# Final combine of the second GNN layer: the two batch-normalised branches, their transpose to node rows, and the residual add, redistributed over ACT, DVE, PE and Pool

A Trainium2 kernel in raw Bass, reviewed for correctness before it was run.

## The reference

~~~python
import numpy as np
import jax
import jax.numpy as jnp
def _softmax(x, axis=-1):
    return jax.nn.softmax(x, axis=axis)
def _gelu(x):
    return jax.nn.gelu(x, approximate=True)
def _silu(x):
    return jax.nn.silu(x)
def _sigmoid(x):
    return jax.nn.sigmoid(x)
def _layernorm(x, axis=-1, eps=1e-05):
    m = jnp.mean(x, axis=axis, keepdims=True)
    v = jnp.var(x, axis=axis, keepdims=True)
    return (x - m) / jnp.sqrt(v + eps)
def _scatter_add(tgt, idx, src, axis=0):
    return tgt.at[idx].add(src)
def _segment_sum(src, seg, n):
    return jax.ops.segment_sum(src, seg, n)
kernel_name = 'mk_gnn_preln_d2_gnn_r8_7e9b3a'
def setup_inputs(seed: int=0):
    np.random.seed(seed)
    _w = jnp.asarray
    def _rec_inputs():
        import jax
        import jax.numpy as jnp
        _gk = jax.random.key(seed)
        x = -0.0001006 + 1 * jax.random.normal(jax.random.fold_in(_gk, 1), (6250, 96), jnp.float32)
        _s = jax.random.randint(jax.random.fold_in(_gk, 2), (50000,), 0, 6250, jnp.int32)
        _d = jax.random.randint(jax.random.fold_in(_gk, 3), (50000,), 0, 6250, jnp.int32)
        _loop = jnp.arange(6250, dtype=jnp.int32)
        src = jnp.concatenate([_s, _d, _loop])
        dst = jnp.concatenate([_d, _s, _loop])
        _o = jnp.argsort(dst, stable=True)
        src = src[_o]
        dst = dst[_o]
        edge_attr_32 = 0.000196303 + 1.00016 * jax.random.normal(jax.random.fold_in(_gk, 11), (106250, 32), jnp.float32)
        return (x, src, dst, edge_attr_32)
    x, src, dst, edge_attr_32 = _rec_inputs()
    def _L0_gnn_setup():
        import jax, jax.numpy as jnp
        import numpy as np
        N, E = (6250, 100000)
        ND, ED = (96, 32)
        def _gelu(x):
            return jax.nn.gelu(x, approximate=False)
        key = jax.random.key(seed)
        ks = jax.random.split(key, 16)
        s = lambda fan_in: 1.0 / np.sqrt(fan_in)
        inp = {'x': jax.random.normal(ks[0], (N, ND), jnp.float32), 'edge_index': jax.random.randint(ks[1], (2, E), 0, N, jnp.int32), 'edge_attr': jax.random.normal(ks[2], (E, ED), jnp.float32), 'mW1': jax.random.uniform(ks[3], (ND + ED, ND), jnp.float32, -s(ND + ED), s(ND + ED)), 'mb1': jnp.zeros((ND,), jnp.float32), 'mW2': jax.random.uniform(ks[4], (ND, ND), jnp.float32, -s(ND), s(ND)), 'mb2': jnp.zeros((ND,), jnp.float32), 'gW1': jax.random.uniform(ks[5], (ND + ED, ND), jnp.float32, -s(ND + ED), s(ND + ED)), 'gb1': jnp.zeros((ND,), jnp.float32), 'gW2': jax.random.uniform(ks[6], (ND, 1), jnp.float32, -s(ND), s(ND)), 'gb2': jnp.zeros((1,), jnp.float32), 'uW1': jax.random.uniform(ks[7], (2 * ND, ND), jnp.float32, -s(2 * ND), s(2 * ND)), 'ub1': jnp.zeros((ND,), jnp.float32), 'uW2': jax.random.uniform(ks[8], (ND, ND), jnp.float32, -s(ND), s(ND)), 'ub2': jnp.zeros((ND,), jnp.float32), 'ln_g': jnp.ones((ND,), jnp.float32), 'ln_b': jnp.zeros((ND,), jnp.float32)}
        return inp
    _L0_gnn_all = _L0_gnn_setup()
    _L0_gnn_in = {k: v for k, v in _L0_gnn_all.items() if k in ('mW1', 'mb1', 'mW2', 'mb2', 'gW1', 'gb1', 'gW2', 'gb2', 'uW1', 'ub1', 'uW2', 'ub2', 'ln_g', 'ln_b')}
    del _L0_gnn_all
    def _L1_gnn_setup():
        import jax, jax.numpy as jnp
        import numpy as np
        N_NODES = 12500
        N_EDGES = 100000
        D = 96
        BN_EPS = 1e-05
        LEAKY_SLOPE = 0.01
        def _batch_norm(h, gamma, beta):
            mu = h.mean(axis=0)
            var = jnp.mean(jnp.square(h - mu), axis=0)
            return gamma * (h - mu) * jax.lax.rsqrt(var + BN_EPS) + beta
        def _forward(x, edge_index, W_self1, W_neigh1, W_pool, b_pool, W_self2, W_neigh2, g1, beta1, g2, beta2):
            src, dst = (edge_index[0], edge_index[1])
            n = x.shape[0]
            deg = jax.ops.segment_sum(jnp.ones((src.shape[0],), x.dtype), dst, num_segments=n)
            agg_sum = jax.ops.segment_sum(x[src], dst, num_segments=n)
            h_mean = agg_sum / jnp.maximum(deg, 1.0)[:, None]
            out1 = x @ W_self1 + h_mean @ W_neigh1
            out1 = _batch_norm(out1, g1, beta1)
            hp = jax.nn.relu(x @ W_pool + b_pool)
            agg_max = jax.ops.segment_max(hp[src], dst, num_segments=n)
            h_max = jnp.where(deg[:, None] > 0, agg_max, 0.0)
            out2 = x @ W_self2 + h_max @ W_neigh2
            out2 = _batch_norm(out2, g2, beta2)
            return jax.nn.leaky_relu(out1 + out2, negative_slope=LEAKY_SLOPE)
        key = jax.random.key(seed)
        ks = jax.random.split(key, 9)
        x = jax.random.normal(ks[0], (N_NODES, D), dtype=jnp.float32)
        edge_index = jax.random.randint(ks[1], (2, N_EDGES), 0, N_NODES, dtype=jnp.int64)
        s = 0.05
        return {'x': x, 'edge_index': edge_index, 'W_self1': jax.random.normal(ks[2], (D, D), dtype=jnp.float32) * s, 'W_neigh1': jax.random.normal(ks[3], (D, D), dtype=jnp.float32) * s, 'W_pool': jax.random.normal(ks[4], (D, D), dtype=jnp.float32) * s, 'b_pool': jax.random.normal(ks[5], (D,), dtype=jnp.float32) * s, 'W_self2': jax.random.normal(ks[6], (D, D), dtype=jnp.float32) * s, 'W_neigh2': jax.random.normal(ks[7], (D, D), dtype=jnp.float32) * s, 'g1': jnp.ones((D,), jnp.float32), 'beta1': jnp.zeros((D,), jnp.float32), 'g2': jnp.ones((D,), jnp.float32), 'beta2': jnp.zeros((D,), jnp.float32)}
    _L1_gnn_all = _L1_gnn_setup()
    _L1_gnn_in = {k: v for k, v in _L1_gnn_all.items() if k in ('W_self1', 'W_neigh1', 'W_pool', 'b_pool', 'W_self2', 'W_neigh2', 'g1', 'beta1', 'g2', 'beta2')}
    del _L1_gnn_all
    return {'x': x, 'src': src, 'dst': dst, 'edge_attr_32': edge_attr_32, 'L0_gnn_mW1': _L0_gnn_in['mW1'], 'L0_gnn_mb1': _L0_gnn_in['mb1'], 'L0_gnn_mW2': _L0_gnn_in['mW2'], 'L0_gnn_mb2': _L0_gnn_in['mb2'], 'L0_gnn_gW1': _L0_gnn_in['gW1'], 'L0_gnn_gb1': _L0_gnn_in['gb1'], 'L0_gnn_gW2': _L0_gnn_in['gW2'], 'L0_gnn_gb2': _L0_gnn_in['gb2'], 'L0_gnn_uW1': _L0_gnn_in['uW1'], 'L0_gnn_ub1': _L0_gnn_in['ub1'], 'L0_gnn_uW2': _L0_gnn_in['uW2'], 'L0_gnn_ub2': _L0_gnn_in['ub2'], 'L0_gnn_ln_g': _L0_gnn_in['ln_g'], 'L0_gnn_ln_b': _L0_gnn_in['ln_b'], 'L1_gnn_W_self1': _L1_gnn_in['W_self1'], 'L1_gnn_W_neigh1': _L1_gnn_in['W_neigh1'], 'L1_gnn_W_pool': _L1_gnn_in['W_pool'], 'L1_gnn_b_pool': _L1_gnn_in['b_pool'], 'L1_gnn_W_self2': _L1_gnn_in['W_self2'], 'L1_gnn_W_neigh2': _L1_gnn_in['W_neigh2'], 'L1_gnn_g1': _L1_gnn_in['g1'], 'L1_gnn_beta1': _L1_gnn_in['beta1'], 'L1_gnn_g2': _L1_gnn_in['g2'], 'L1_gnn_beta2': _L1_gnn_in['beta2']}
def reference(x, src, dst, edge_attr_32, L0_gnn_mW1, L0_gnn_mb1, L0_gnn_mW2, L0_gnn_mb2, L0_gnn_gW1, L0_gnn_gb1, L0_gnn_gW2, L0_gnn_gb2, L0_gnn_uW1, L0_gnn_ub1, L0_gnn_uW2, L0_gnn_ub2, L0_gnn_ln_g, L0_gnn_ln_b, L1_gnn_W_self1, L1_gnn_W_neigh1, L1_gnn_W_pool, L1_gnn_b_pool, L1_gnn_W_self2, L1_gnn_W_neigh2, L1_gnn_g1, L1_gnn_beta1, L1_gnn_g2, L1_gnn_beta2):
    import jax
    import jax.numpy as jnp
    def _L0_gnn_ref(x, edge_index, edge_attr, mW1, mb1, mW2, mb2, gW1, gb1, gW2, gb2, uW1, ub1, uW2, ub2, ln_g, ln_b):
        import jax, jax.numpy as jnp
        import numpy as np
        N, E = (6250, 100000)
        ND, ED = (96, 32)
        def _gelu(x):
            return jax.nn.gelu(x, approximate=False)
        src, dst = (edge_index[0], edge_index[1])
        edge_input = jnp.concatenate([x[src], edge_attr], axis=-1)
        messages = _gelu(edge_input @ mW1 + mb1) @ mW2 + mb2
        gates = jax.nn.sigmoid(_gelu(edge_input @ gW1 + gb1) @ gW2 + gb2)
        aggregated = jax.ops.segment_sum(messages * gates, dst, num_segments=x.shape[0])
        combined = jnp.concatenate([x, aggregated], axis=-1)
        update = _gelu(combined @ uW1 + ub1) @ uW2 + ub2
        h = x + update
        mu = jnp.mean(h, axis=-1, keepdims=True)
        var = jnp.mean(jnp.square(h - mu), axis=-1, keepdims=True)
        return (h - mu) * jax.lax.rsqrt(var + 1e-05) * ln_g + ln_b
    def _L1_gnn_ref(x, edge_index, W_self1, W_neigh1, W_pool, b_pool, W_self2, W_neigh2, g1, beta1, g2, beta2):
        import jax, jax.numpy as jnp
        import numpy as np
        N_NODES = 12500
        N_EDGES = 100000
        D = 96
        BN_EPS = 1e-05
        LEAKY_SLOPE = 0.01
        def _batch_norm(h, gamma, beta):
            mu = h.mean(axis=0)
            var = jnp.mean(jnp.square(h - mu), axis=0)
            return gamma * (h - mu) * jax.lax.rsqrt(var + BN_EPS) + beta
        def _forward(x, edge_index, W_self1, W_neigh1, W_pool, b_pool, W_self2, W_neigh2, g1, beta1, g2, beta2):
            src, dst = (edge_index[0], edge_index[1])
            n = x.shape[0]
            deg = jax.ops.segment_sum(jnp.ones((src.shape[0],), x.dtype), dst, num_segments=n)
            agg_sum = jax.ops.segment_sum(x[src], dst, num_segments=n)
            h_mean = agg_sum / jnp.maximum(deg, 1.0)[:, None]
            out1 = x @ W_self1 + h_mean @ W_neigh1
            out1 = _batch_norm(out1, g1, beta1)
            hp = jax.nn.relu(x @ W_pool + b_pool)
            agg_max = jax.ops.segment_max(hp[src], dst, num_segments=n)
            h_max = jnp.where(deg[:, None] > 0, agg_max, 0.0)
            out2 = x @ W_self2 + h_max @ W_neigh2
            out2 = _batch_norm(out2, g2, beta2)
            return jax.nn.leaky_relu(out1 + out2, negative_slope=LEAKY_SLOPE)
        return _forward(x, edge_index, W_self1, W_neigh1, W_pool, b_pool, W_self2, W_neigh2, g1, beta1, g2, beta2)
    edge_index = jnp.stack([src, dst])
    h = jnp.maximum(_layernorm(x, axis=-1), 0.0)
    x = x + _L0_gnn_ref(h, edge_index, edge_attr_32, L0_gnn_mW1, L0_gnn_mb1, L0_gnn_mW2, L0_gnn_mb2, L0_gnn_gW1, L0_gnn_gb1, L0_gnn_gW2, L0_gnn_gb2, L0_gnn_uW1, L0_gnn_ub1, L0_gnn_uW2, L0_gnn_ub2, L0_gnn_ln_g, L0_gnn_ln_b)
    h = jnp.maximum(_layernorm(x, axis=-1), 0.0)
    x = x + _L1_gnn_ref(h, edge_index, L1_gnn_W_self1, L1_gnn_W_neigh1, L1_gnn_W_pool, L1_gnn_b_pool, L1_gnn_W_self2, L1_gnn_W_neigh2, L1_gnn_g1, L1_gnn_beta1, L1_gnn_g2, L1_gnn_beta2)
    return x
_drawn_inputs = setup_inputs
def setup_inputs(seed=0):
    import zlib
    import numpy as np
    out = dict(_drawn_inputs(seed))
    spreads = {'L0_gnn_mb1': (0.0, 0.301),
     'L0_gnn_mb2': (0.0, 0.1),
     'L0_gnn_gb1': (0.0, 2.0),
     'L0_gnn_ub1': (0.0, 0.281),
     'L0_gnn_ub2': (0.0, 0.1),
     'L0_gnn_ln_g': (1.0, 0.2),
     'L0_gnn_ln_b': (0.0, 0.1),
     'L1_gnn_g1': (1.0, 0.2),
     'L1_gnn_beta1': (0.0, 0.1),
     'L1_gnn_g2': (1.0, 0.2),
     'L1_gnn_beta2': (0.0, 0.1)}
    factors = {'L0_gnn_gW1': 7.775, 'L0_gnn_gW2': 8.0, 'L1_gnn_b_pool': 8.0}
    for name, (base, spread) in spreads.items():
        noise = np.random.default_rng([zlib.crc32(name.encode()), seed]).standard_normal(out[name].shape)
        drawn = base * np.exp(spread * noise) if base else spread * noise
        out[name] = jnp.asarray(drawn.astype(out[name].dtype))
    for name, factor in factors.items():
        out[name] = (out[name] * factor).astype(out[name].dtype)
    return out
~~~

## The kernel before

This version passed the check below.

Parts that the change does not touch are left out, as marked.

~~~python
from contextlib import ExitStack
import concourse.bass as bass
from concourse import mybir
F32 = mybir.dt.float32
I32 = mybir.dt.int32
ALU = mybir.AluOpType
ACT = mybir.ActivationFunctionType
P = 128
N, E, D, DE = 6250, 106250, 96, 32
GROUP = 4
CHUNK = 4 * P
NCH = -(-N // CHUNK)
NPAD = NCH * CHUNK
NT = NPAD // P
LAST = N - (NCH - 1) * CHUNK
ET = -(-E // (P * GROUP)) * GROUP
EPAD = ET * P
NG = ET // GROUP
RING = 4
ROW0 = 2 * D
ROW1 = 2 * D + 1
BN_EPS = LN_EPS = 1e-5
class Step:
    def __init__(self, turn, slot, unroll, count):
        self.turn, self.slot, self.unroll, self.count = turn, slot, unroll, count
    def item(self, lag=0):
# ... lines 27 to 30 left out
        if isinstance(at, int) and not 0 <= at < self.count:
            return None
        return at, slot, turn
def walk(engine, count, lags, unroll, peeled, body):
# ... lines 35 to 41 left out
def walk_edges(engine, lags, body):
    walk(engine, NG, lags, RING, 2 * RING, body)
def walk_nodes(engine, lags, body):
    walk(engine, NCH, lags, 2, 6, body)
def wait(engine, sem, value):
# ... lines 47 to 50 left out
def gnn(nc, x, src_lanes, dst_lanes, dst_next_lanes, dst_ext, edge_attr_t,
        mW1, mb1, mW2, mb2, gW1, gb1, gW2, gb2, uW1, ub1, uW2, ub2, ln_g, ln_b,
        W_self1, W_neigh1, W_pool, b_pool, W_self2, W_neigh2, g1, beta1, g2, beta2, out):
    with ExitStack() as ctx:
        def sb(name, shape, dt=F32):
            return ctx.enter_context(nc.sbuf_tensor(name, shape, dt))
        def sem(name):
            return ctx.enter_context(nc.semaphore(name))
        def sems(name, n):
            return [sem(f"{name}{i}") for i in range(n)]
        table0 = nc.dram_tensor("table0", (NPAD, ROW0), F32)
        table1 = nc.dram_tensor("table1", (NPAD, ROW1), F32)
        same_dst = nc.dram_tensor("same_dst", (EPAD,), F32)
        inv_degree = nc.dram_tensor("inv_degree", (NPAD,), F32)
        x_nodes = sb("x_nodes", [P, NT, D])
        h_nodes = sb("h_nodes", [P, NT, D])
        h_feat = sb("h_feat", [D + 1, NPAD])
        sum_feat = sb("sum_feat", [D + 1, NPAD])
        max_feat = sb("max_feat", [D, NPAD])
        rows = sb("rows", [P, RING, GROUP * ROW1])
        indices = sb("indices", [P, RING, GROUP], I32)
        stream = sb("stream", [P, RING, CHUNK])
        pre = sb("pre", [P, 2, GROUP * ROW0])
        gate_act = sb("gate_act", [P, 2, GROUP, D])
        msg = sb("msg", [P, 2, GROUP, D + 1])
        logit = sb("logit", [P, 2, GROUP])
        tanh = sb("tanh", [P, 2, GROUP])
        gate = sb("gate", [P, 2, GROUP])
        onehot = sb("onehot", [P, RING, GROUP, P])
        scanned = sb("scanned", [D, 2, GROUP * P])
        ends = sb("ends", [P, 2, GROUP, D])
        h_tile = sb("h_tile", [P, 2, 4, D])
        h_chunk = sb("h_chunk", [D + 1, 2, CHUNK])
        u_chunk = sb("u_chunk", [D + 1, 2, CHUNK])
        y_tile = sb("y_tile", [P, 2, 4, D])
        out_rows = sb("out_rows", [P, 2, 4 * ROW1])
        mean_chunk, scaled1, scaled2 = u_chunk, u_chunk, h_chunk
        stats = sb("stats", [P, 2, 4, 6])
        mv = sb("mv", [P, 2, 4, 2])
        rstd = sb("rstd", [P, 2, 4])
        nmr = sb("nmr", [P, 2, 4])
        mv2 = sb("mv2", [P, 2, 4, 2])
        rstd2 = sb("rstd2", [P, 2, 4])
        nmr2 = sb("nmr2", [P, 2, 4])
        var_eps = sb("var_eps", [P, 4])
        var_eps2 = sb("var_eps2", [P, 4])
        power = sb("power", [P, 4])
        degree = sb("degree", [P, NT])
        dst_i = sb("dst_i", [P, ET], I32)
        dst_rel = sb("dst_rel", [P, ET])
        is_end = sb("is_end", [P, ET])
        ident = sb("ident", [P, P])
        columns = sb("columns", [P, P])
        lane = sb("lane", [P, 1])
        ones = sb("ones", [P, P])
        w_table0 = sb("w_table0", [D + 1, ROW0])
        w_edge = sb("w_edge", [P, GROUP, ROW0])
        w_gate = sb("w_gate", [P, D])
# ... lines 109 to 124 left out
        bn_rstd = sb("bn_rstd", [D, 2])
        bn_a = sb("bn_a", [D, 2])
        bn_am = sb("bn_am", [D, 2])
        bn_c = sb("bn_c", [D, 3])
        ps = ctx.enter_context(nc.psum_tensor("ps", [P, 8, 512], F32))
# ... lines 130 to 204 left out
        sums_cleared = sem("sums_cleared")
        turned = sem("turned")
        scan_done = sem("scan_done")
        onehot1_done = sem("onehot1_done")
        turned_back = sem("turned_back")
        ends_done = sem("ends_done")
        picked = sem("picked")
        rows_summed = sem("rows_summed")
        sums_added = sem("sums_added")
        maxima_added = sem("maxima_added")
        degree_moved = sem("degree_moved")
        degree_inverted = sem("degree_inverted")
        inverse_stored = sem("inverse_stored")
        inverse_loaded = sems("inverse_loaded", 2)
        e_mean = sem("e_mean")
        e_out = sem("e_out")
        e_stats = sem("e_stats")
        e_kept = sem("e_kept")
        e_bn = sem("e_bn")
        e_pow = sem("e_pow")
        f_scaled1 = sem("f_scaled1")
        f_scaled2 = sem("f_scaled2")
        f_evac = sem("f_evac")
        f_leaky = sem("f_leaky")
        f_turned = sem("f_turned")
        f_added = sem("f_added")
        f_stored = sems("f_stored", 2)
        block = ctx.enter_context(nc.Block())
        staging = rows[:, :, :].rearrange("p a b -> p (a b)").bitcast(I32)
        row_dst = staging[:, 0:ET]
        row_prev = staging[:, ET:2 * ET]
        next_i = is_end[:, :].bitcast(I32)
        same = onehot[:, :, :, :].rearrange("p a b c -> p (a b c)")[:, 0:ET]
        N_EDGE_LOADS = 4
        N_TABLE_WEIGHTS, N_EDGE_WEIGHTS, N_NODE_WEIGHTS = 5, 5 + 2 * GROUP, 15
        X_PIECES = ((0, 1), (1, 4), (4, 8), (8, NCH))
        def as_row(v):
            return v.rearrange("(a n) -> a n", a=1)
        def as_column(v):
            return v.rearrange("(n a) -> n a", a=1)
        def rows0(slot):
            return rows[:, slot, 0:GROUP * ROW0]
        def tile_rows(t):
            return t.rearrange("(t p) f -> p t f", p=P)
        @block.sync
        def _(sp):
            def load_x(k):
                first, end = X_PIECES[k]
                sp.dma_start(x_nodes[:, first * 4:end * 4, :], x[:, first * 4:end * 4, :]).then_inc(x_loaded[k], 16)
            load_x(0)
            load_x(1)
# ... lines 256 to 270 left out
            def store0(step):
                if (c := step.item(3)):
                    at, slot, turn = c
                    wait(sp, a_evac, at + 1)
                    sp.dma_start(tile_rows(table0)[:, bass.ds(at * 4, 4), :],
                                 pre[:, slot, :].rearrange("p (t f) -> p t f", f=ROW0)).then_inc(a_stored[slot], 16)
            walk_nodes(sp, 3, store0)
            sp.wait_ge(same_made, 1)
            sp.dma_start(same_dst.rearrange("(p t) -> p t", p=P), same).then_inc(same_stored, 16)
# ... lines 280 to 331 left out
            def store_out(step):
                if (c := step.item(3)):
                    at, slot, turn = c
                    wait(sp, f_added, at + 1)
                    sp.dma_start(out[:, bass.ds(at * 4, 4), :], y_tile[:, slot, :, :]).then_inc(f_stored[slot], 16)
            walk_nodes(sp, 3, store_out)
            sp.wait_ge(f_stored[0], 16 * ((NCH + 1) // 2))
            sp.wait_ge(f_stored[1], 16 * (NCH // 2))
        @block.gpsimd
        def _(pool):
            nc.gpsimd.memset(power[:, :], -0.5).then_inc(consts_made, 1)
            nc.gpsimd.memset(ident[:, :], 0.0).then_inc(consts_made, 1)
            nc.gpsimd.memset(ones[:, :], 1.0).then_inc(consts_made, 1)
            pool.wait_ge(consts_made, 3)
            nc.gpsimd.affine_select(out=ident[:, :], in_=ident[:, :], compare_op=ALU.not_equal, fill=1.0,
# ... lines 347 to 352 left out
            def prepare(step):
# ... lines 354 to 365 left out
                if (c := step.item(2)):
# ... lines 367 to 372 left out
                    nc.gpsimd.tensor_tensor(chunk, chunk, shift_ln[:, :].unsqueeze(1).to_broadcast([P, 4, D]), ALU.add)\
                      .then_inc(a_shifted, 1)
            walk_nodes(pool, 2, prepare)
            pool.wait_ge(a_shifted, NCH)
            nc.gpsimd.memset(h_feat[D:D + 1, :], 1.0).then_inc(biases_made, 1)
            pool.wait_ge(a_stored[0], 16 * ((NCH + 1) // 2))
            pool.wait_ge(a_stored[1], 16 * (NCH // 2))
            pool.wait_ge(same_made, 1)
            def gather0(step):
# ... lines 382 to 385 left out
                for j in range(GROUP):
                    nc.gpsimd.indirect_dma_start(
                        rows[:, slot, j * ROW0:(j + 1) * ROW0], None, table0[:, :],
                        bass.IndirectOffsetOnAxis(ap=indices[:, slot, j:j + 1], axis=0)).then_inc(gathered[slot], 16)
            walk_edges(pool, 0, gather0)
            def update(step):
                if (c := step.item(3)):
# ... lines 393 to 395 left out
                    hold(pool, pool_passed)
                    nc.gpsimd.tensor_scalar(var_eps2[:, :], mv2[:, slot, :, 1], LN_EPS, None, ALU.add)\
                      .then_inc(c_eps2, 1)
                    wait(pool, c_eps2, at + 1)
                    wait(pool, c_h, at - 1)
                    nc.gpsimd.tensor_tensor(rstd2[:, slot, :], var_eps2[:, :], power[:, :], ALU.pow)\
                      .then_inc(c_rstd2, 1)
                if (c := step.item(1)):
# ... lines 404 to 406 left out
                    hold(pool, pool_passed)
                    nc.gpsimd.tensor_scalar(var_eps[:, :], mv[:, slot, :, 1], LN_EPS, None, ALU.add)\
                      .then_inc(c_eps, 1)
                    wait(pool, c_eps, at + 1)
                    wait(pool, c_norm, at - 1)
                    nc.gpsimd.tensor_tensor(rstd[:, slot, :], var_eps[:, :], power[:, :], ALU.pow)\
                      .then_inc(c_rstd, 1)
            walk(pool, NCH, 5, 2, 8, update)
            pool.wait_ge(c_stored[0], 16 * ((NCH + 1) // 2))
            pool.wait_ge(c_stored[1], 16 * (NCH // 2))
            def gather1(step):
                at, slot, turn = step.item()
                wait(pool, index1_loaded[slot], (turn + 1) * 16)
                wait(pool, rows_summed, at - RING + 1)
                hold(pool, pool_passed)
                for j in range(GROUP):
                    nc.gpsimd.indirect_dma_start(
                        rows[:, slot, j * ROW1:(j + 1) * ROW1], None, table1[:, :],
                        bass.IndirectOffsetOnAxis(ap=indices[:, slot, j:j + 1], axis=0)).then_inc(gathered1[slot], 16)
            walk_edges(pool, 0, gather1)
            pool.wait_ge(e_bn, 2)
            nc.gpsimd.tensor_scalar(bn_c[:, 0:2], bn_mv[:, :, 1], BN_EPS, None, ALU.add).then_inc(e_pow, 1)
            pool.wait_ge(e_pow, 1)
            nc.gpsimd.tensor_tensor(bn_rstd[:, :], bn_c[:, 0:2], power[0:D, 0:2], ALU.pow).then_inc(e_pow, 1)
        @block.scalar
        def _(act):
            for to, of in ((w_table0[0:D, 0:D], mW1[0:D, :]), (w_table0[0:D, D:ROW0], gW1[0:D, :]),
                           (w_table0[D:D + 1, 0:D], as_row(mb1)), (w_table0[D:D + 1, D:ROW0], as_row(gb1)),
                           (shift_ln[:, :], ln_b.partition_broadcast(P))):
                act.dma_start(to, of).then_inc(table_weights_loaded, 16)
            def prepare(step):
                if (c := step.item(1)):
                    at, slot, turn = c
                    wait(act, a_nmr, at + 1)
                    wait(act, a_turned, at - 1)
                    wait(act, a_kept, 2 * (at - 1))
                    for j in range(4):
                        last = nc.scalar.activation(h_tile[:, slot, j, :], x_nodes[:, bass.ds(at * 4 + j, 1), :]
                                                    .rearrange("p a f -> p (a f)"), ACT.Relu,
                                                    bias=nmr[:, slot, j:j + 1], scale=rstd[:, slot, j:j + 1])
                    last.then_inc(a_h, 1)
                if (c := step.item(3)):
                    at, slot, turn = c
                    wait(act, a_product, at + 1)
                    wait(act, a_stored[slot], turn * 16)
                    nc.scalar.activation(pre[:, slot, :].rearrange("p (b f) -> p b f", b=2),
                                         ps[:, 2 + 2 * slot:4 + 2 * slot, 0:2 * ROW0], ACT.Copy).then_inc(a_evac, 1)
            walk_nodes(act, 3, prepare)
            act.wait_ge(a_stored[0], 16 * ((NCH + 1) // 2))
            act.wait_ge(a_stored[1], 16 * (NCH // 2))
# ... lines 457 to 474 left out
            def update(step):
                if (c := step.item(2)):
# ... lines 477 to 479 left out
                    for j in range(4):
                        last = nc.scalar.activation(y_tile[:, slot, j, :], h_tile[:, slot, j, :], ACT.Identity,
                                                    bias=nmr[:, slot, j:j + 1], scale=rstd[:, slot, j:j + 1])
                    last.then_inc(c_norm, 1)
                if (c := step.item(5)):
                    at, slot, turn = c
                    wait(act, c_copied, at + 1)
                    nc.scalar.activation(h_feat[0:D, bass.ds(at * CHUNK, CHUNK)], ps[0:D, 4 + slot, :], ACT.Copy)\
                      .then_inc(c_kept, 1)
                if (c := step.item(0)):
                    at, slot, turn = c
                    wait(act, c_u, at + 1)
                    wait(act, c_update, at - 1)
                    nc.scalar.activation(u_chunk[0:D, slot, :], ps[0:D, slot, :], ACT.Gelu).then_inc(c_gelu, 1)
                if (c := step.item(5)):
                    at, slot, turn = c
# ... lines 496 to 499 left out
                if (c := step.item(4)):
# ... lines 501 to 503 left out
                    for j in range(4):
                        last = nc.scalar.activation(out_rows[:, slot, j * ROW1:j * ROW1 + D],
                                                    x_nodes[:, bass.ds(at * 4 + j, 1), :]
                                                    .rearrange("p a f -> p (a f)"), ACT.Relu,
                                                    bias=nmr2[:, slot, j:j + 1], scale=rstd2[:, slot, j:j + 1])
# ... lines 509 to 511 left out
                if (c := step.item(1)):
                    at, slot, turn = c
                    wait(act, turned_back, at + 1)
                    wait(act, picked, at - 1)
                    for j in range(GROUP):
                        last = nc.scalar.activation(ends[:, slot % 2, j, :], ps[:, 2 + slot % 2, j * D:(j + 1) * D],
                                                    ACT.Copy, scale=is_end[:, bass.ds(at * GROUP + j, 1)])
                    last.then_inc(ends_done, 1)
            walk_edges(act, 1, edges1)
            def outs(step):
                if (c := step.item(2)):
                    at, slot, turn = c
                    wait(act, e_out, at + 1)
                    nc.scalar.activation(sum_feat[0:D, bass.ds(at * CHUNK, CHUNK)], ps[0:D, 2 + slot, :], ACT.Copy)
                    nc.scalar.activation(max_feat[:, bass.ds(at * CHUNK, CHUNK)], ps[0:D, 4 + slot, :], ACT.Copy)\
                      .then_inc(e_kept, 1)
            walk_nodes(act, 2, outs)
            act.wait_ge(e_bn, 8)
            def finish(step):
                if (c := step.item(0)):
                    at, slot, turn = c
                    wait(act, f_turned, at - 1)
                    nc.scalar.activation(scaled1[0:D, slot, :], sum_feat[0:D, bass.ds(at * CHUNK, CHUNK)],
                                         ACT.Identity, bias=bn_c[:, 2:3], scale=bn_a[:, 0:1]).then_inc(f_scaled1, 1)
                if (c := step.item(2)):
                    at, slot, turn = c
                    wait(act, f_turned, at + 1)
                    wait(act, f_stored[slot], turn * 16)
                    nc.scalar.activation(y_tile[:, slot, :, :].rearrange("p t f -> p (t f)"), ps[:, 6 + slot, 0:4 * D],
                                         ACT.Copy).then_inc(f_evac, 1)
            walk_nodes(act, 2, finish)
        @block.tensor
        def _(pe):
            pe.wait_ge(consts_made, 4)
            pe.wait_ge(table_weights_loaded, 16 * N_TABLE_WEIGHTS)
            pe.wait_ge(cleared, 2)
            def prepare(step):
                if (c := step.item(1)):
                    at, slot, turn = c
                    wait(pe, a_h, at + 1)
                    wait(pe, a_copied, at - 1)
                    for j in range(4):
                        last = nc.tensor.transpose(ps[0:D, slot, j * P:(j + 1) * P], h_tile[:, slot, j, :], ident[:, :])
                    last.then_inc(a_turned, 1)
                if (c := step.item(2)):
# ... lines 557 to 559 left out
                    for j in range(4):
                        last = nc.tensor.matmul(ps[:, 2 + 2 * slot + j // 2, (j % 2) * ROW0:(j % 2 + 1) * ROW0],
                                                h_chunk[:, slot, j * P:(j + 1) * P], w_table0[:, :],
                                                start=True, stop=True)
                    last.then_inc(a_product, 1)
            walk_nodes(pe, 2, prepare)
            pe.wait_ge(dst_float, 1)
            half = ET // 2
            for k in range(2):
                last = nc.tensor.matmul(ps[:, 6 + k, 0:half], ones[0:1, :], dst_rel[0:1, k * half:(k + 1) * half],
                                        start=True, stop=True)
            last.then_inc(base_spread, 1)
            pe.wait_ge(dst_ready, 3)
            pe.wait_ge(edge_weights_loaded, 16 * N_EDGE_WEIGHTS)
            nc.tensor.transpose(ps[0:D, 6, 0:D], w_m2[:, :], ident[0:D, 0:D]).then_inc(m2_turned, 1)
            pe.wait_ge(m2_copied, 1)
            nc.tensor.matmul(ps[0:D + 1, 7, 0:D], w_m2t[:, :], w_u1_agg[:, :], start=True, stop=True)\
              .then_inc(u1_product, 1)
            pe.wait_ge(a_evac, NCH)
            pe.wait_ge(a_copied, NCH)
            def edges0(step):
                if (c := step.item(0)):
# ... lines 582 to 584 left out
                    for j in range(GROUP // 2):
                        last = nc.tensor.matmul(
                            ps[:, 2 * (slot % 2) + j, 0:2 * ROW0], stream[:, slot, 0:P],
                            w_edge[:, 2 * j:2 * j + 2, :].rearrange("p t f -> p (t f)"), start=True, stop=True)
# ... lines 589 to 641 left out
            def edges1(step):
                if (c := step.item(2)):
# ... lines 644 to 646 left out
                    for j in range(GROUP):
                        last = nc.tensor.matmul(ps[0:D, 6 + slot % 2, j * P:(j + 1) * P], ends[:, slot % 2, j, :],
                                                onehot[:, slot, j, :], start=True, stop=True)
                    last.then_inc(picked, 1)
                if (c := step.item(0)):
# ... lines 652 to 654 left out
                    for j in range(GROUP):
                        last = nc.tensor.transpose(ps[0:D, slot % 2, j * P:(j + 1) * P],
                                                   rows[:, slot, j * ROW1 + D + 1:(j + 1) * ROW1], ident[:, :])
                    last.then_inc(turned, 1)
                if (c := step.item(1)):
# ... lines 660 to 662 left out
                    for j in range(GROUP):
                        last = nc.tensor.transpose(ps[:, 2 + slot % 2, j * D:(j + 1) * D],
                                                   scanned[:, slot % 2, j * P:(j + 1) * P], ident[0:D, 0:D])
                    last.then_inc(turned_back, 1)
                if (c := step.item(0)):
# ... lines 668 to 670 left out
                    for j in range(GROUP):
                        last = nc.tensor.matmul(ps[0:D + 1, 4 + slot % 2, j * P:(j + 1) * P],
                                                rows[:, slot, j * ROW1:j * ROW1 + D + 1],
                                                onehot[:, slot, j, :], start=True, stop=True)
                    last.then_inc(rows_summed, 1)
            walk_edges(pe, 2, edges1)
            pe.wait_ge(sums_added, ET)
            pe.wait_ge(maxima_added, ET)
            pe.wait_ge(c_kept, NCH)
            def outs(step):
                at, slot, turn = step.item()
                h = h_feat[0:D, bass.ds(at * CHUNK, CHUNK)]
                wait(pe, e_kept, at - 1)
                nc.tensor.matmul(ps[0:D, 4 + slot, :], w_self[:, 1, :], h, start=True, stop=False)
                nc.tensor.matmul(ps[0:D, 4 + slot, :], w_neigh[:, 1, :], max_feat[:, bass.ds(at * CHUNK, CHUNK)],
                                 start=False, stop=True)
                nc.tensor.matmul(ps[0:D, 2 + slot, :], w_self[:, 0, :], h, start=True, stop=False)
                wait(pe, e_mean, at + 1)
                nc.tensor.matmul(ps[0:D, 2 + slot, :], w_neigh[:, 0, :], mean_chunk[0:D, slot, :],
                                 start=False, stop=True).then_inc(e_out, 1)
            walk_nodes(pe, 0, outs)
            def finish(step):
                if (c := step.item(1)):
                    at, slot, turn = c
                    wait(pe, f_scaled1, at + 1)
                    wait(pe, f_scaled2, at + 1)
                    wait(pe, f_evac, at - 1)
                    for j in range(4):
                        for scaled in (scaled1, scaled2):
                            last = nc.tensor.matmul(ps[:, 6 + slot, j * D:(j + 1) * D],
                                                    scaled[0:D, slot, j * P:(j + 1) * P], ident[0:D, 0:D],
                                                    start=scaled is scaled1, stop=scaled is scaled2)
                    last.then_inc(f_turned, 1)
            walk_nodes(pe, 1, finish)
        @block.vector
        def _(dve):
            nc.vector.memset(w_edge[:, :, :], 0.0).then_inc(edge_weights_zero, 1)
            nc.vector.memset(h_chunk[D:D + 1, :, :], 1.0).then_inc(cleared, 1)
            nc.vector.memset(u_chunk[D:D + 1, :, :], 1.0).then_inc(cleared, 1)
            nc.vector.memset(msg[:, :, :, D:D + 1], 1.0).then_inc(sums_zero, 1)
            def moments(of, to, slot, done, ready):
                hold(dve, dve_passed)
                for j in range(4):
                    nc.vector.bn_stats(stats[:, slot, j, :], of(j)).then_inc(done[0], 1)
                wait(dve, done[0], done[1])
                hold(dve, dve_passed)
                for j in range(4):
                    last = nc.vector.bn_aggr(to[:, slot, j, :], stats[:, slot, j, :])
                last.then_inc(ready, 1)
            def minus_mean_rstd(of, rstd, to, slot, done):
                nc.vector.scalar_tensor_tensor(out=to[:, slot, :], in0=of[:, slot, :, 0], scalar=-1.0,
                                               in1=rstd[:, slot, :], op0=ALU.mult, op1=ALU.mult).then_inc(done, 1)
            def node_tile(t, at, j):
                return t[:, bass.ds(at * 4 + j, 1), :].rearrange("p a f -> p (a f)")
            def prepare(step):
                if (c := step.item(0)):
                    at, slot, turn = c
                    wait(dve, a_nmr, at - 1)
                    if isinstance(at, int):
                        for k, (first, _) in enumerate(X_PIECES):
                            if at == first:
                                dve.wait_ge(x_loaded[k], 16)
                    moments(lambda j: node_tile(x_nodes, at, j), mv, slot, (a_bn, 4 * at + 4), a_stats)
                if (c := step.item(1)):
                    at, slot, turn = c
# ... lines 736 to 738 left out
                if (c := step.item(2)):
                    at, slot, turn = c
                    wait(dve, a_turned, at + 1)
                    wait(dve, a_product, at - 1)
                    nc.vector.tensor_copy(h_chunk[0:D, slot, :], ps[0:D, slot, :]).then_inc(a_copied, 1)
                    nc.vector.tensor_copy(h_nodes[:, bass.ds(at * 4, 4), :], h_tile[:, slot, :, :]).then_inc(a_kept, 1)
                    wait(dve, a_copied, at + 1)
                    nc.vector.tensor_copy(h_feat[0:D, bass.ds(at * CHUNK, CHUNK)], h_chunk[0:D, slot, :])\
                      .then_inc(a_kept, 1)
            walk_nodes(dve, 2, prepare)
            dve.wait_ge(edges_loaded, 16 * N_EDGE_LOADS)
            nc.vector.tensor_tensor(same, row_dst, row_prev, ALU.is_equal).then_inc(same_made, 1)
            nc.vector.tensor_copy(dst_rel[:, :], dst_i[:, :]).then_inc(dst_float, 1)
            nc.vector.tensor_tensor(is_end[:, :], dst_i[:, :], next_i, ALU.not_equal).then_inc(dst_float, 1)
            dve.wait_ge(columns_made, 2)
            nc.vector.tensor_scalar(lane[:, :], lane[:, :], float(P - 1), None, ALU.is_ge).then_inc(dst_float, 1)
            dve.wait_ge(dst_float, 3)
            nc.vector.tensor_scalar(is_end[:, :], is_end[:, :], lane[:, 0:1], None, ALU.max).then_inc(dst_ready, 1)
            dve.wait_ge(base_spread, 1)
            half = ET // 2
# ... lines 759 to 766 left out
            nc.vector.tensor_copy(w_m2t[:, 0:D], ps[0:D, 6, 0:D]).then_inc(m2_copied, 1)
            nc.vector.tensor_scalar(b_gate[:, :], b_gate[:, :], 0.5, None, ALU.mult).then_inc(u1_ready, 1)
            dve.wait_ge(u1_product, 1)
            nc.vector.tensor_copy(w_u1_sum[:, :], ps[0:D + 1, 7, 0:D]).then_inc(u1_ready, 1)
# ... lines 771 to 822 left out
            def update(step):
# ... lines 824 to 828 left out
                if (c := step.item(3)):
# ... lines 830 to 834 left out
                    wait(dve, c_ln, 2 * at + 1)
                    nc.vector.tensor_tensor(chunk, chunk, y, ALU.add).then_inc(c_ln, 1)
                    wait(dve, c_ln, 2 * at + 2)
                    moments(lambda j: node_tile(x_nodes, at, j), mv2, slot, (c_bn2, 4 * at + 4), c_stats2)
# ... lines 839 to 843 left out
                if (c := step.item(5)):
                    at, slot, turn = c
                    wait(dve, c_turned, at + 1)
                    wait(dve, c_pool, at - 1)
                    nc.vector.tensor_copy(h_chunk[0:D, slot, :], ps[0:D, 4 + slot, :]).then_inc(c_copied, 1)
                if (c := step.item(1)):
                    at, slot, turn = c
                    wait(dve, c_update, at + 1)
                    wait(dve, c_norm, at - 1)
                    nc.vector.tensor_tensor(h_tile[:, slot, :, :], ps[:, 2 + slot, 0:4 * D]
                                            .rearrange("p (t f) -> p t f", f=D),
                                            h_nodes[:, bass.ds(at * 4, 4), :], ALU.add).then_inc(c_hs, 1)
                    wait(dve, c_hs, at + 1)
                    moments(lambda j: h_tile[:, slot, j, :], mv, slot, (c_bn, 4 * at + 4), c_stats)
            nc.vector.memset(max_feat[:, :], 0.0).then_inc(maxima_zero, 1)
            dve.wait_ge(node_weights_loaded, 16 * N_NODE_WEIGHTS)
            dve.wait_ge(a_kept, 2 * NCH)
# ... lines 861 to 866 left out
            def edges1(step):
# ... lines 868 to 878 left out
                for j in range(GROUP):
# ... lines 880 to 885 left out
                    if one:
                        at, slot, turn = one
                        window = sum_feat[:, bass.ds(sum_base[j], P)]
                        wait(dve, sums_added, at * GROUP + j)
                        nc.vector.tensor_tensor(window, window, ps[0:D + 1, 4 + slot % 2, j * P:(j + 1) * P], ALU.add)\
                          .then_inc(sums_added, 1)
                    if three:
                        at, slot, turn = three
                        window = max_feat[:, bass.ds(max_base[j], P)]
                        wait(dve, maxima_added, at * GROUP + j)
                        nc.vector.tensor_tensor(window, window, ps[0:D, 6 + slot % 2, j * P:(j + 1) * P], ALU.max)\
                          .then_inc(maxima_added, 1)
                if zero:
# ... lines 899 to 902 left out
                    nc.vector.tensor_tensor_scan(scanned[:, slot % 2, :], stream[0:D, slot, :], ps[0:D, slot % 2, :],
                                                 0.0, ALU.mult, ALU.max).then_inc(scan_done, 1)
            walk_edges(dve, 3, edges1)
            dve.wait_ge(degree_moved, 16)
            nc.vector.tensor_scalar(degree[:, :], degree[:, :], 1.0, None, ALU.max).then_inc(degree_inverted, 1)
            dve.wait_ge(degree_inverted, 1)
            nc.vector.reciprocal(degree[:, :], degree[:, :]).then_inc(degree_inverted, 1)
            def outs(step):
                if (c := step.item(0)):
                    at, slot, turn = c
                    wait(dve, inverse_loaded[slot], (turn + 1) * 16)
                    wait(dve, e_out, at - 1)
                    nc.vector.tensor_tensor(mean_chunk[0:D, slot, :], sum_feat[0:D, bass.ds(at * CHUNK, CHUNK)],
                                            stream[0:D, slot, :], ALU.mult).then_inc(e_mean, 1)
                if (c := step.item(2)):
                    at, slot, turn = c
                    wait(dve, e_kept, at + 1)
                    hold(dve, dve_passed)
                    width = LAST if isinstance(at, int) and at == NCH - 1 else CHUNK
                    for k, kept in enumerate((sum_feat, max_feat)):
                        nc.vector.bn_stats(bn_stats[:, k, bass.ds(at, 1), :].rearrange("p a f -> p (a f)"),
                                           kept[0:D, bass.ds(at * CHUNK, width)]).then_inc(e_stats, 1)
            walk_nodes(dve, 2, outs)
            dve.wait_ge(e_stats, 2 * NCH)
            for k in range(2):
                nc.vector.bn_aggr(bn_mv[:, k, :], bn_stats[:, k, :, :]).then_inc(e_bn, 1)
            dve.wait_ge(e_bn, 2)
            dve.wait_ge(e_pow, 2)
            nc.vector.tensor_tensor(bn_a[:, :], bn_scale[:, :], bn_rstd[:, :], ALU.mult).then_inc(e_bn, 1)
            dve.wait_ge(e_bn, 3)
            nc.vector.tensor_tensor(bn_am[:, :], bn_a[:, :], bn_mv[:, :, 0], ALU.mult).then_inc(e_bn, 1)
            dve.wait_ge(e_bn, 4)
            nc.vector.tensor_tensor(bn_am[:, :], bn_shift[:, :], bn_am[:, :], ALU.subtract).then_inc(e_bn, 1)
            dve.wait_ge(e_bn, 5)
            nc.vector.tensor_tensor(bn_c[:, 2:3], bn_am[:, 0:1], bn_am[:, 1:2], ALU.add).then_inc(e_bn, 3)
            dve.wait_ge(e_kept, NCH)
            def finish(step):
                if (c := step.item(0)):
                    at, slot, turn = c
                    wait(dve, f_turned, at - 1)
                    nc.vector.tensor_scalar(scaled2[0:D, slot, :], max_feat[:, bass.ds(at * CHUNK, CHUNK)],
                                            bn_a[:, 1:2], None, ALU.mult).then_inc(f_scaled2, 1)
                if (c := step.item(3)):
                    at, slot, turn = c
                    wait(dve, f_evac, at + 1)
                    y = y_tile[:, slot, :, :].rearrange("p t f -> p (t f)")
                    nc.vector.scalar_tensor_tensor(out=y, in0=y, scalar=0.01, in1=y, op0=ALU.mult, op1=ALU.max)\
                      .then_inc(f_leaky, 1)
                    wait(dve, f_leaky, at + 1)
                    nc.vector.tensor_tensor(y, y, x_nodes[:, bass.ds(at * 4, 4), :].rearrange("p t f -> p (t f)"),
                                            ALU.add).then_inc(f_added, 1)
            walk_nodes(dve, 3, finish)
_WEIGHTS = ["L0_gnn_mW1", "L0_gnn_mb1", "L0_gnn_mW2", "L0_gnn_mb2", "L0_gnn_gW1", "L0_gnn_gb1", "L0_gnn_gW2",
            "L0_gnn_gb2", "L0_gnn_uW1", "L0_gnn_ub1", "L0_gnn_uW2", "L0_gnn_ub2", "L0_gnn_ln_g", "L0_gnn_ln_b",
            "L1_gnn_W_self1", "L1_gnn_W_neigh1", "L1_gnn_W_pool", "L1_gnn_b_pool", "L1_gnn_W_self2",
            "L1_gnn_W_neigh2", "L1_gnn_g1", "L1_gnn_beta1", "L1_gnn_g2", "L1_gnn_beta2"]
def kernel(**inputs):
    import numpy as _np
    import concourse.bacc as _bacc
    from concourse import mybir as _mybir
    from concourse.bass_utils import run_bass_kernel_spmd as _run
    def lanes(v):
        return v.reshape(ET, P).T
    src = _np.pad(_np.asarray(inputs["src"]), (0, EPAD - E))
    dst = _np.pad(_np.asarray(inputs["dst"]), (1, EPAD - E + 1), constant_values=(-1, N))
    laid = {
        "x": _np.pad(_np.asarray(inputs["x"]), ((0, NPAD - N), (0, 0))).reshape(NT, P, D).transpose(1, 0, 2),
        "src_lanes": lanes(src),
        "dst_lanes": lanes(dst[1:EPAD + 1]),
        "dst_next_lanes": lanes(dst[2:EPAD + 2]),
        "dst_ext": dst[0:EPAD + 1],
        "edge_attr_t": _np.pad(_np.asarray(inputs["edge_attr_32"]), ((0, EPAD - E), (0, 0)))
# ... lines 975 to 980 left out
    for name, a in laid.items():
        a = _np.ascontiguousarray(a)
        arrays[f"in_{name}"] = a
        args.append(nc.dram_tensor(f"in_{name}", a.shape, _mybir.dt.from_np(a.dtype), kind="ExternalInput").ap())
    args.append(nc.dram_tensor("out_0", (P, NT, D), _mybir.dt.float32, kind="ExternalOutput").ap())
# ... lines 986 to 989 left out
~~~

## The change

The last loop joins the two batch-normalised branches, turns them from feature-major to node-major, applies the leaky ReLU and adds the residual. This version joins the branches before the turn: ACT scales and shifts the first branch, and DVE multiplies the second by its scale and adds the first in one `scalar_tensor_tensor`. PE then needs four plain transposes per chunk instead of eight accumulating identity matmuls. The residual add moves from DVE to Pool, which is otherwise idle in this phase.

~~~diff
--- before.py
+++ after.py
@@ -83,9 +83,9 @@
         h_chunk = sb("h_chunk", [D + 1, 2, CHUNK])
         u_chunk = sb("u_chunk", [D + 1, 2, CHUNK])
         y_tile = sb("y_tile", [P, 2, 4, D])
         out_rows = sb("out_rows", [P, 2, 4 * ROW1])
-        mean_chunk, scaled1, scaled2 = u_chunk, u_chunk, h_chunk
+        mean_chunk, scaled1, summed_parts = u_chunk, u_chunk, h_chunk
         stats = sb("stats", [P, 2, 4, 6])
         mv = sb("mv", [P, 2, 4, 2])
         rstd = sb("rstd", [P, 2, 4])
         nmr = sb("nmr", [P, 2, 4])
@@ -222,9 +222,9 @@
         e_kept = sem("e_kept")
         e_bn = sem("e_bn")
         e_pow = sem("e_pow")
         f_scaled1 = sem("f_scaled1")
-        f_scaled2 = sem("f_scaled2")
+        f_summed = sem("f_summed")
         f_evac = sem("f_evac")
         f_leaky = sem("f_leaky")
         f_turned = sem("f_turned")
         f_added = sem("f_added")
@@ -427,8 +427,15 @@
             pool.wait_ge(e_bn, 2)
             nc.gpsimd.tensor_scalar(bn_c[:, 0:2], bn_mv[:, :, 1], BN_EPS, None, ALU.add).then_inc(e_pow, 1)
             pool.wait_ge(e_pow, 1)
             nc.gpsimd.tensor_tensor(bn_rstd[:, :], bn_c[:, 0:2], power[0:D, 0:2], ALU.pow).then_inc(e_pow, 1)
+            def finish(step):
+                if (c := step.item(3)):
+                    at, slot, turn = c
+                    wait(pool, f_leaky, at + 1)
+                    y = y_tile[:, slot, :, :]
+                    nc.gpsimd.tensor_tensor(y, y, x_nodes[:, bass.ds(at * 4, 4), :], ALU.add).then_inc(f_added, 1)
+            walk_nodes(pool, 3, finish)
         @block.scalar
         def _(act):
             for to, of in ((w_table0[0:D, 0:D], mW1[0:D, :]), (w_table0[0:D, D:ROW0], gW1[0:D, :]),
                            (w_table0[D:D + 1, 0:D], as_row(mb1)), (w_table0[D:D + 1, D:ROW0], as_row(gb1)),
@@ -529,9 +536,9 @@
             act.wait_ge(e_bn, 8)
             def finish(step):
                 if (c := step.item(0)):
                     at, slot, turn = c
-                    wait(act, f_turned, at - 1)
+                    wait(act, f_summed, at - 1)
                     nc.scalar.activation(scaled1[0:D, slot, :], sum_feat[0:D, bass.ds(at * CHUNK, CHUNK)],
                                          ACT.Identity, bias=bn_c[:, 2:3], scale=bn_a[:, 0:1]).then_inc(f_scaled1, 1)
                 if (c := step.item(2)):
                     at, slot, turn = c
@@ -691,16 +698,13 @@
             walk_nodes(pe, 0, outs)
             def finish(step):
                 if (c := step.item(1)):
                     at, slot, turn = c
-                    wait(pe, f_scaled1, at + 1)
-                    wait(pe, f_scaled2, at + 1)
+                    wait(pe, f_summed, at + 1)
                     wait(pe, f_evac, at - 1)
                     for j in range(4):
-                        for scaled in (scaled1, scaled2):
-                            last = nc.tensor.matmul(ps[:, 6 + slot, j * D:(j + 1) * D],
-                                                    scaled[0:D, slot, j * P:(j + 1) * P], ident[0:D, 0:D],
-                                                    start=scaled is scaled1, stop=scaled is scaled2)
+                        last = nc.tensor.transpose(ps[:, 6 + slot, j * D:(j + 1) * D],
+                                                   summed_parts[0:D, slot, j * P:(j + 1) * P], ident[0:D, 0:D])
                     last.then_inc(f_turned, 1)
             walk_nodes(pe, 1, finish)
         @block.vector
         def _(dve):
@@ -938,20 +942,20 @@
             dve.wait_ge(e_kept, NCH)
             def finish(step):
                 if (c := step.item(0)):
                     at, slot, turn = c
+                    wait(dve, f_scaled1, at + 1)
                     wait(dve, f_turned, at - 1)
-                    nc.vector.tensor_scalar(scaled2[0:D, slot, :], max_feat[:, bass.ds(at * CHUNK, CHUNK)],
-                                            bn_a[:, 1:2], None, ALU.mult).then_inc(f_scaled2, 1)
+                    nc.vector.scalar_tensor_tensor(out=summed_parts[0:D, slot, :],
+                                                   in0=max_feat[:, bass.ds(at * CHUNK, CHUNK)], scalar=bn_a[:, 1:2],
+                                                   in1=scaled1[0:D, slot, :], op0=ALU.mult, op1=ALU.add)\
+                      .then_inc(f_summed, 1)
                 if (c := step.item(3)):
                     at, slot, turn = c
                     wait(dve, f_evac, at + 1)
-                    y = y_tile[:, slot, :, :].rearrange("p t f -> p (t f)")
+                    y = y_tile[:, slot, :, :]
                     nc.vector.scalar_tensor_tensor(out=y, in0=y, scalar=0.01, in1=y, op0=ALU.mult, op1=ALU.max)\
                       .then_inc(f_leaky, 1)
-                    wait(dve, f_leaky, at + 1)
-                    nc.vector.tensor_tensor(y, y, x_nodes[:, bass.ds(at * 4, 4), :].rearrange("p t f -> p (t f)"),
-                                            ALU.add).then_inc(f_added, 1)
             walk_nodes(dve, 3, finish)
 _WEIGHTS = ["L0_gnn_mW1", "L0_gnn_mb1", "L0_gnn_mW2", "L0_gnn_mb2", "L0_gnn_gW1", "L0_gnn_gb1", "L0_gnn_gW2",
             "L0_gnn_gb2", "L0_gnn_uW1", "L0_gnn_ub1", "L0_gnn_uW2", "L0_gnn_ub2", "L0_gnn_ln_g", "L0_gnn_ln_b",
             "L1_gnn_W_self1", "L1_gnn_W_neigh1", "L1_gnn_W_pool", "L1_gnn_b_pool", "L1_gnn_W_self2",
~~~

## The check

The check is the build for the chip, then a run in the instruction-level simulator with its race detector on. The run must end, and the outputs must be finite and agree with the reference within bounds. The ways it can end:

A. it passes
B. a data race: two accesses to the same memory (SBUF, PSUM or DRAM) that nothing orders, a PSUM bank conflict among them
C. a semaphore race: a wait that different increments can meet, or an increment or clear that is not ordered with a wait and can change what the wait sees
D. deadlock or hang: instructions wait on each other for ever, whether the build finds the cycle, the simulator stops, or the run times out
E. NaN or inf turns up in an output or on the way
F. wrong values: finite, but they differ from the reference by more than the check allows
G. a read of memory that was never written or still holds another tile's data, or an access out of bounds
H. the build refuses the kernel: no space, an operand or instruction that the hardware rules do not allow, or a check of the builder such as low-precision accumulation
I. the chip stops the program with an error

## The review, before the run

NCH = ceil(6250/512) = 13. Every slotted node buffer here has two slots, so reuse for item `at` must wait for item `at-2`, that is, a count of `at-1` where the semaphore rises by one per item.

**`u_chunk` (`scaled1`).** ACT writes it and DVE now reads it after `wait(dve, f_scaled1, at + 1)`. ACT reuses a slot after `wait(act, f_summed, at - 1)`, so DVE has finished item `at-2`. PE no longer reads this buffer in the loop, so dropping ACT's `f_turned` wait is right. Its earlier use as `mean_chunk` is closed by `act.wait_ge(e_bn, 8)`, where the increments are 2+1+1+1+3 = 8. That chain passes through `e_kept` and so through all PE reads.

**`h_chunk` (`summed_parts`).** DVE writes after `wait(dve, f_turned, at - 1)`, and PE reads after `wait(pe, f_summed, at + 1)`. PE sees ACT's work transitively through DVE. Entry to the phase is ordered as it was for `scaled2`.

**PSUM banks 6 and 7.** PE writes after `wait(pe, f_evac, at - 1)`. ACT reads after `f_turned` reaches `at+1`. The earlier DVE reads are closed by `pe.wait_ge(maxima_added, ET)`. PE may write one bank while ACT reads the other, which does not collide.

**`y_tile`.** The chain is ACT evacuation, `f_evac`, DVE leaky, `f_leaky`, Pool add, `f_added`, SP store, `f_stored`. ACT reuses a slot only after `wait(act, f_stored[slot], turn * 16)`, which covers Pool's access as well as DVE's. DVE no longer needs to wait for its own leaky, because the next reader is on another engine and waits for it.

**`x_nodes` on Pool.** The last write is DVE's `tensor_tensor(chunk, chunk, y, ALU.add)`. DVE waits for its completion with `wait(dve, c_ln, 2 * at + 2)` long before it issues any leaky, so `f_leaky` orders it for Pool. Pool's `wait_ge(e_bn, 2)` also follows it.

**Counts.** `f_scaled1`, `f_summed`, `f_turned`, `f_evac`, `f_leaky` and `f_added` each have one incrementing engine and rise by one per item, to 13. No remaining visible line uses `scaled2` or `f_scaled2`.

**Deadlock.** In step s, DVE needs ACT's item s, which needs `f_summed` for s-2 from DVE's step s-2. DVE also needs `f_turned` for s-2, from PE's step s-1. That needs the sum from DVE's step s-2 and the evacuation of s-4 from ACT's step s-2. DVE's lag-3 part needs the evacuation of s-3 in ACT's step s-1. That needs the store of s-5, whose leaky ran in DVE's step s-2. Every edge from DVE's step s points to an earlier step, or to ACT's lag-0 part of the same step, which DVE does not block. Pool's lag 3 matches SP's, and six peeled steps exceed the lag.

**Operands.** `scalar_tensor_tensor` takes [96,512] inputs that both start at partition 0 and a [96,1] scalar. The transpose is [96,128] to [128,96] fp32 with `ident[0:D, 0:D]`, the same form as the existing turn of `scanned`. The Trainium skill's PSUM page says an engine seeding or clearing hazard arises only where something accumulates; nothing does in these banks now. Pool touches SBUF only. Its [P,4,D] add has a precedent in `prepare`. The skill's SBUF page describes the Pool/DVE read-port conflict as blocking, so it costs time only.

**Numerics.** max·a1 + (sum·a0 + c) is the old sum in fp32. `bn_c[:, 2:3]` still enters once. Padded columns stay in their own rows and were scaled before as well.

**Least trust.** The Pool `finish` loop deserves it: a register-valued wait followed directly by `tensor_tensor` with a dynamic slice, without the `hold` that some Pool blocks use. The Pool `pow` in `update` already follows register waits without a `hold`, and the DVE form of this add had none either. The bodies of `hold` and `walk` are not shown, so a small doubt remains.

A 0.92, B 0.03, C 0.01, D 0.01, E 0.003, F 0.01, G 0.002, H 0.012, I 0.003

Forecast: A

## The result

The version passed the check.

## Why

The pass rests on every buffer keeping a chain from its last reader to its next writer after the work changed engines. The slotted buffers have two slots over 13 chunks, so chunk `at` reuses the slot of chunk `at-2`.

**`u_chunk` as `scaled1`.** ACT writes it and the reader is now DVE, held by `wait(dve, f_scaled1, at + 1)`. ACT's reuse wait becomes `wait(act, f_summed, at - 1)`, which is reached when DVE has summed chunks 0 to `at-2`. Keeping `f_turned` there would also have been safe, since PE's turn follows DVE's sum. The new wait only frees ACT earlier. With no reuse wait ACT could overwrite a slot DVE still reads, a data race. Had DVE summed in place into `scaled1`, PE would read `u_chunk` again and `f_summed` would be too early.

**`h_chunk` as `summed_parts`.** DVE writes after `wait(dve, f_turned, at - 1)` and PE reads after `wait(pe, f_summed, at + 1)`. PE no longer waits for ACT's `f_scaled1` directly. DVE's sum already followed `f_scaled1`, and PE reads only the sum.

**Banks 6 and 7.** The two sides are `wait(pe, f_evac, at - 1)` before PE's write and ACT's `wait(act, f_turned, at + 1)` before its read. Both are unchanged. Each transpose writes its own 96 columns and nothing accumulates, so dropping the `start`/`stop` pair loses no sum.

**`y_tile`.** Chunk `at` passes from ACT to DVE on `f_evac`, to Pool on `wait(pool, f_leaky, at + 1)`, and to SP on `wait(sp, f_added, at + 1)`. ACT reuses the slot only after `wait(act, f_stored[slot], turn * 16)`. That end of the chain covers the new engine with no further semaphore. If Pool had waited for `f_evac`, it and DVE would have updated the same tile unordered. If DVE had kept its add, the residual would have been added twice and `f_added` counted twice.

**`x_nodes`.** Pool only reads it here. DVE's last add to it is waited for by DVE itself with `wait(dve, c_ln, 2 * at + 2)`, well before any `f_leaky` increment.

**Progress.** In step s, DVE waits for ACT's chunk s, and ACT's wait before it is for `f_summed` from DVE's step s-2. DVE's other lag-0 wait leads to PE's step s-1, then to DVE's and ACT's steps s-2. Its lag-3 wait leads to ACT's step s-1, then through the store to DVE's step s-2. No path returns to DVE's step in hand.

**Values.** The old PSUM group added `sum*a0 + c` and `max*a1`. The new instruction adds the same two terms once, in fp32, with the constant only in ACT's bias.

The evidence does not settle what `hold` and `walk` do inside, since their bodies are left out above. Nor does it show how much each wait mattered, because runs with one removed are not run. No timing is shown, so whether the change is faster is not run.

## On a chip

The simulator pass leaves open the real cost of Pool's add beside DVE instructions with two SBUF inputs, and the device's own values; no chip run is shown. On the Vector engine page of the Trainium skill, the hang between unwaited Vector instructions needs two SBUF inputs starting in different quadrants, and both inputs of the new `scalar_tensor_tensor` start at partition 0.

## The review in hindsight

The forecast was right. The deciding step was following each moved access to the wait that frees its buffer: `f_summed` frees `scaled1` because PE no longer reads it, and `f_stored` frees `y_tile` after Pool as well as DVE. The step-by-step walk of the new ACT and DVE cycle, with chunk numbers, closed a place where a deadlock could have been introduced.

One sentence is loose. "an engine seeding or clearing hazard arises only where something accumulates" is not how the cited PSUM page puts it. The page's closer support is its note that four transposes packed into one bank are fine because nothing accumulates, which is the layout of this loop.

The place given least trust, Pool's loop without `hold`, did not stop the check. The comparison with Pool's `pow` was only partly apt, since a `hold` stands earlier in that same block. The review's other precedent, the former DVE add, came after waits with no `hold` in its loop. What `hold` is for cannot be read from the printed lines.

## What to carry to other kernels

When work moves to another engine, list the readers and writers of each buffer again and check that the reuse wait names an event after the new last reader. Before a reuse wait moves to an earlier event, check that no engine still reads or writes that buffer after the event, unless another wait covers that access, as with `scaled1` once PE reads `summed_parts` instead. When an engine becomes both producer and consumer in one loop, walk the waits with step numbers and see that each leads to an earlier step or to an unblocked part of the same one.
